# DLRM tower: reordering the end of the batch pipeline, with a separate pair buffer and a chunk-by-chunk first layer for the last batch

A Trainium2 kernel in raw Bass, reviewed for correctness before it was run.

## The reference

~~~python
import numpy as np
import jax
import jax.numpy as jnp
def _softmax(x, axis=-1):
    return jax.nn.softmax(x, axis=axis)
def _gelu(x):
    return jax.nn.gelu(x, approximate=True)
def _silu(x):
    return jax.nn.silu(x)
def _sigmoid(x):
    return jax.nn.sigmoid(x)
def _layernorm(x, axis=-1, eps=1e-05):
    m = jnp.mean(x, axis=axis, keepdims=True)
    v = jnp.var(x, axis=axis, keepdims=True)
    return (x - m) / jnp.sqrt(v + eps)
def _scatter_add(tgt, idx, src, axis=0):
    return tgt.at[idx].add(src)
def _segment_sum(src, seg, n):
    return jax.ops.segment_sum(src, seg, n)
kernel_name = 'mk_dlrm_tower_d1_rec_r8_8a7ec1'
def setup_inputs(seed: int=0):
    np.random.seed(seed)
    _w = jnp.asarray
    def _rec_inputs():
        import jax
        import jax.numpy as jnp
        _tk = jax.random.key(seed)
        ids = jnp.stack([jax.random.randint(jax.random.fold_in(_tk, 200 + f), (2048,), 0, v, jnp.int32) for f, v in enumerate([1000, 12500, 1250, 1000, 12500, 1250, 1250, 1250, 125000, 1000, 1250, 12500, 12500, 12500, 1250, 1250, 12500, 1250, 1250, 12500, 1250, 1000, 12500, 1250, 1000, 1000])], axis=1)
        tbl_0 = 0.05 * jax.random.normal(jax.random.fold_in(_tk, 500 + 0), (1000, 128), jnp.float32)
        tbl_1 = 0.05 * jax.random.normal(jax.random.fold_in(_tk, 500 + 1), (12500, 128), jnp.float32)
        tbl_2 = 0.05 * jax.random.normal(jax.random.fold_in(_tk, 500 + 2), (1250, 128), jnp.float32)
        tbl_3 = 0.05 * jax.random.normal(jax.random.fold_in(_tk, 500 + 3), (1000, 128), jnp.float32)
        tbl_4 = 0.05 * jax.random.normal(jax.random.fold_in(_tk, 500 + 4), (12500, 128), jnp.float32)
        tbl_5 = 0.05 * jax.random.normal(jax.random.fold_in(_tk, 500 + 5), (1250, 128), jnp.float32)
        tbl_6 = 0.05 * jax.random.normal(jax.random.fold_in(_tk, 500 + 6), (1250, 128), jnp.float32)
        tbl_7 = 0.05 * jax.random.normal(jax.random.fold_in(_tk, 500 + 7), (1250, 128), jnp.float32)
        tbl_8 = 0.05 * jax.random.normal(jax.random.fold_in(_tk, 500 + 8), (125000, 128), jnp.float32)
        tbl_9 = 0.05 * jax.random.normal(jax.random.fold_in(_tk, 500 + 9), (1000, 128), jnp.float32)
        tbl_10 = 0.05 * jax.random.normal(jax.random.fold_in(_tk, 500 + 10), (1250, 128), jnp.float32)
        tbl_11 = 0.05 * jax.random.normal(jax.random.fold_in(_tk, 500 + 11), (12500, 128), jnp.float32)
        tbl_12 = 0.05 * jax.random.normal(jax.random.fold_in(_tk, 500 + 12), (12500, 128), jnp.float32)
        tbl_13 = 0.05 * jax.random.normal(jax.random.fold_in(_tk, 500 + 13), (12500, 128), jnp.float32)
        tbl_14 = 0.05 * jax.random.normal(jax.random.fold_in(_tk, 500 + 14), (1250, 128), jnp.float32)
        tbl_15 = 0.05 * jax.random.normal(jax.random.fold_in(_tk, 500 + 15), (1250, 128), jnp.float32)
        tbl_16 = 0.05 * jax.random.normal(jax.random.fold_in(_tk, 500 + 16), (12500, 128), jnp.float32)
        tbl_17 = 0.05 * jax.random.normal(jax.random.fold_in(_tk, 500 + 17), (1250, 128), jnp.float32)
        tbl_18 = 0.05 * jax.random.normal(jax.random.fold_in(_tk, 500 + 18), (1250, 128), jnp.float32)
        tbl_19 = 0.05 * jax.random.normal(jax.random.fold_in(_tk, 500 + 19), (12500, 128), jnp.float32)
        tbl_20 = 0.05 * jax.random.normal(jax.random.fold_in(_tk, 500 + 20), (1250, 128), jnp.float32)
        tbl_21 = 0.05 * jax.random.normal(jax.random.fold_in(_tk, 500 + 21), (1000, 128), jnp.float32)
        tbl_22 = 0.05 * jax.random.normal(jax.random.fold_in(_tk, 500 + 22), (12500, 128), jnp.float32)
        tbl_23 = 0.05 * jax.random.normal(jax.random.fold_in(_tk, 500 + 23), (1250, 128), jnp.float32)
        tbl_24 = 0.05 * jax.random.normal(jax.random.fold_in(_tk, 500 + 24), (1000, 128), jnp.float32)
        tbl_25 = 0.05 * jax.random.normal(jax.random.fold_in(_tk, 500 + 25), (1000, 128), jnp.float32)
        _rk = jax.random.fold_in(_tk, 7)
        r_dense_features = -0.000520686 + 1.00062 * jax.random.normal(jax.random.fold_in(_rk, 101), (2048, 128), jnp.float32)
        W_top1 = 0.0405887 * jax.random.normal(jax.random.fold_in(_tk, 801), (607, 512), jnp.float32)
        W_top2 = 0.0441942 * jax.random.normal(jax.random.fold_in(_tk, 802), (512, 256), jnp.float32)
        W_top3 = 0.0625 * jax.random.normal(jax.random.fold_in(_tk, 803), (256, 1), jnp.float32)
        b_top1 = jnp.zeros((512,), jnp.float32)
        b_top2 = jnp.zeros((256,), jnp.float32)
        return (r_dense_features, ids, tbl_0, tbl_1, tbl_2, tbl_3, tbl_4, tbl_5, tbl_6, tbl_7, tbl_8, tbl_9, tbl_10, tbl_11, tbl_12, tbl_13, tbl_14, tbl_15, tbl_16, tbl_17, tbl_18, tbl_19, tbl_20, tbl_21, tbl_22, tbl_23, tbl_24, tbl_25, W_top1, b_top1, W_top2, b_top2, W_top3)
    r_dense_features, ids, tbl_0, tbl_1, tbl_2, tbl_3, tbl_4, tbl_5, tbl_6, tbl_7, tbl_8, tbl_9, tbl_10, tbl_11, tbl_12, tbl_13, tbl_14, tbl_15, tbl_16, tbl_17, tbl_18, tbl_19, tbl_20, tbl_21, tbl_22, tbl_23, tbl_24, tbl_25, W_top1, b_top1, W_top2, b_top2, W_top3 = _rec_inputs()
    def _L0_rec_setup():
        import jax, jax.numpy as jnp
        import numpy as np
        F = 26
        N = F + 1
        _TRIU_I, _TRIU_J = np.triu_indices(N, k=1)
        key = jax.random.key(seed)
        k1, k2 = jax.random.split(key)
        B, D = (2048, 128)
        dense_features = jax.random.normal(k1, (B, D), dtype=jnp.float32)
        sparse_features = jax.random.normal(k2, (B, F, D), dtype=jnp.float32)
        return {'dense_features': dense_features, 'sparse_features': sparse_features}
    _L0_rec_all = _L0_rec_setup()
    _L0_rec_in = {k: v for k, v in _L0_rec_all.items() if k in ()}
    del _L0_rec_all
    return {'r_dense_features': r_dense_features, 'ids': ids, 'tbl_0': tbl_0, 'tbl_1': tbl_1, 'tbl_2': tbl_2, 'tbl_3': tbl_3, 'tbl_4': tbl_4, 'tbl_5': tbl_5, 'tbl_6': tbl_6, 'tbl_7': tbl_7, 'tbl_8': tbl_8, 'tbl_9': tbl_9, 'tbl_10': tbl_10, 'tbl_11': tbl_11, 'tbl_12': tbl_12, 'tbl_13': tbl_13, 'tbl_14': tbl_14, 'tbl_15': tbl_15, 'tbl_16': tbl_16, 'tbl_17': tbl_17, 'tbl_18': tbl_18, 'tbl_19': tbl_19, 'tbl_20': tbl_20, 'tbl_21': tbl_21, 'tbl_22': tbl_22, 'tbl_23': tbl_23, 'tbl_24': tbl_24, 'tbl_25': tbl_25, 'W_top1': W_top1, 'b_top1': b_top1, 'W_top2': W_top2, 'b_top2': b_top2, 'W_top3': W_top3}
def reference(r_dense_features, ids, tbl_0, tbl_1, tbl_2, tbl_3, tbl_4, tbl_5, tbl_6, tbl_7, tbl_8, tbl_9, tbl_10, tbl_11, tbl_12, tbl_13, tbl_14, tbl_15, tbl_16, tbl_17, tbl_18, tbl_19, tbl_20, tbl_21, tbl_22, tbl_23, tbl_24, tbl_25, W_top1, b_top1, W_top2, b_top2, W_top3):
    import jax
    import jax.numpy as jnp
    def _L0_rec_ref(dense_features, sparse_features):
        import jax, jax.numpy as jnp
        import numpy as np
        F = 26
        N = F + 1
        _TRIU_I, _TRIU_J = np.triu_indices(N, k=1)
        combined = jnp.concatenate([dense_features[:, None, :], sparse_features], axis=1)
        interactions = jnp.einsum('bnd,bmd->bnm', combined, combined)
        interactions_flat = interactions[:, _TRIU_I, _TRIU_J]
        return jnp.concatenate([dense_features, interactions_flat], axis=1)
    e = jnp.stack([tbl_0[ids[:, 0]], tbl_1[ids[:, 1]], tbl_2[ids[:, 2]], tbl_3[ids[:, 3]], tbl_4[ids[:, 4]], tbl_5[ids[:, 5]], tbl_6[ids[:, 6]], tbl_7[ids[:, 7]], tbl_8[ids[:, 8]], tbl_9[ids[:, 9]], tbl_10[ids[:, 10]], tbl_11[ids[:, 11]], tbl_12[ids[:, 12]], tbl_13[ids[:, 13]], tbl_14[ids[:, 14]], tbl_15[ids[:, 15]], tbl_16[ids[:, 16]], tbl_17[ids[:, 17]], tbl_18[ids[:, 18]], tbl_19[ids[:, 19]], tbl_20[ids[:, 20]], tbl_21[ids[:, 21]], tbl_22[ids[:, 22]], tbl_23[ids[:, 23]], tbl_24[ids[:, 24]], tbl_25[ids[:, 25]]], axis=1)
    z = _L0_rec_ref(r_dense_features, e)
    z = z.reshape(z.shape[0], -1)
    h = jnp.concatenate([z, r_dense_features], axis=1)
    h = jnp.maximum(h @ W_top1 + b_top1, 0.0)
    h = jnp.maximum(h @ W_top2 + b_top2, 0.0)
    y = h @ W_top3
    return y
_drawn_inputs = setup_inputs
def setup_inputs(seed=0):
    import zlib
    import numpy as np
    out = dict(_drawn_inputs(seed))
    spreads = {'b_top1': (0.0, 0.1), 'b_top2': (0.0, 0.1)}
    factors = {}
    for name, (base, spread) in spreads.items():
        noise = np.random.default_rng([zlib.crc32(name.encode()), seed]).standard_normal(out[name].shape)
        drawn = base * np.exp(spread * noise) if base else spread * noise
        out[name] = jnp.asarray(drawn.astype(out[name].dtype))
    for name, factor in factors.items():
        out[name] = (out[name] * factor).astype(out[name].dtype)
    return out
~~~

## The kernel before

This version passed the check below.

~~~python
import concourse.bass as bass
from concourse import mybir
from contextlib import ExitStack
TABLES = 26
def dlrm_tower(nc, dense, ids, tables, hot_ids, hot_tables, w_pair, w_dense, b1, w2, b2, w3, out):
    fp32 = mybir.dt.float32
    i32 = mybir.dt.int32
    ALU = mybir.AluOpType
    ACT = mybir.ActivationFunctionType
    fp32r = mybir.dt.float32r
    P = 128
    D = dense.shape[1]
    GATHERED, HOT = len(tables), len(hot_tables)
    NG = GATHERED + 1
    N = NG + HOT
    SLOTS = 2
    BATCH = SLOTS * P
    BATCHES = dense.shape[0] // BATCH
    LANES = 4
    GROUPS = P // LANES
    GC = LANES * N
    QF = 4
    CHUNKS = -(-NG // QF)
    CUTS = [NG * q // CHUNKS for q in range(CHUNKS + 1)]
    RG = 4
    ROUNDS = GROUPS // RG
    HALF = N // 2
    NW = N + HALF
    PAIR_N = 9
    PAIR_K = PAIR_N * HALF
    KP = N // PAIR_N
    RUN = SLOTS * GROUPS
    H1, H2 = w_dense.shape[1], w2.shape[1] // (w_dense.shape[1] // P)
    C1, C2 = H1 // P, H2 // P
    OUTS = C1 + C2
    MLP_BANKS = 3
    HOT_ROWS = hot_tables[0].shape[0]
    HC = -(-HOT_ROWS // P)
    HR = HOT_ROWS // HC
    HP = 2
    PAIRS = HOT // HP
    ROUNDS_AFTER = [[[0, 1], [2, 3, 4], [5, 6, 7], [], [], []],
                    [[], [], [0, 1, 2], [3, 4, 5], [6, 7], []]]
    LOOKUPS_AFTER = [[[], [], [], [0], [], [1]],
                     [[], [2], [], [], [], []]]
    LAYER1_AFTER, LAYER23_AFTER = 4, 5
    MARKS_AFTER = [[[(1, 4, 8)], [], [], [(2, 0, 3)], [(2, 3, 6)], [(2, 6, 8)]],
                   [[], [(0, 0, 2)], [(0, 2, 4)], [(0, 4, 6)], [(0, 6, 8)], [(1, 0, 4)]]]
    BUFFER = [0, 1, 0]
    LAST_USER = [1, 3, 2]
    assert CHUNKS == 6 and PAIRS == 3 and HC == 8 and HR * HC == HOT_ROWS and HOT == PAIRS * HP
    assert all(table.shape[0] == HOT_ROWS for table in hot_tables)
    def features(q):
        return range(CUTS[q], CUTS[q + 1])
    def chunk(i, t, q):
        return (i * SLOTS + t) * CHUNKS + q
    def layer1_of(i):
        return i * OUTS + C1
    def tiles(i, t):
        return i * SLOTS + t
    out_v = out.rearrange("b o -> o b")
    ctx = ExitStack()
    with ctx:
        def sb(name, shape, dt=fp32):
            return ctx.enter_context(nc.sbuf_tensor(name, shape, dt))
        def ps(name, shape):
            return ctx.enter_context(nc.psum_tensor(name, shape, fp32))
        def sem(name):
            return ctx.enter_context(nc.semaphore(name))
        raw_ids = sb("raw_ids", [P, SLOTS * BATCHES * GATHERED], i32)
        wrap = sb("wrap", [P, SLOTS * BATCHES * GATHERED], i32)
        rows_of = sb("rows_of", [P, GATHERED], i32)
        last_of = sb("last_of", [P, GATHERED], i32)
        index = sb("index", [P, SLOTS * BATCHES * GATHERED], i32)
        index_now = [sb(f"index_now{t}", [P, GATHERED], i32) for t in range(SLOTS)]
        ident = sb("ident", [P, P])
        x = [sb(f"x{t}", [P, NG, D]) for t in range(SLOTS)]
        x_t = [sb(f"x_t{t}", [D, P * N]) for t in range(SLOTS)]
        prod_store = sb("prod_store", [P, GC * SLOTS * GROUPS])
        prod = prod_store[0:GC, :].rearrange("p (c t g) -> p c t g", c=GC, t=SLOTS)
        hot_raw = prod_store[0:HR, 0:HOT * HC * D].rearrange("p (h x) -> p h x", h=HOT)
        hot_hi = sb("hot_hi", [HR, HOT, HC * D], fp32r)
        hot_lo = sb("hot_lo", [HR, HOT, HC * D], fp32r)
        hot_index_raw = x_t[0][0:HOT, 0:SLOTS * BATCHES * P].bitcast(i32)
        wrap_hot = x_t[1][0:HOT, 0:SLOTS * BATCHES * P].bitcast(i32)
        hot_index = sb("hot_index", [P, SLOTS * BATCHES * P], fp32r)
        pick_raw = sb("pick_raw", [P, HOT, P])
        pick = sb("pick", [P, HOT, P], fp32r)
        row_of = sb("row_of", [HR, HC], i32)
        row_number = sb("row_number", [HR, HC])
        marks = [sb(f"marks{b}", [HR, HC, HP * BATCH], fp32r) for b in range(2)]
        dense_new = sb("dense_new", [D, LANES, SLOTS, GROUPS])
        dense_t = sb("dense_t", [D, BATCH])
        pairs = sb("pairs", [PAIR_K, KP, LANES, RUN])
        w_pair_sb = sb("w_pair_sb", [PAIR_K, KP, H1])
        w_dense2 = sb("w_dense2", [D, 2, H1])
        w_dense_sb = sb("w_dense_sb", [D, H1])
        w2_sb = sb("w2_sb", [P, C1, H2])
        w3_sb = sb("w3_sb", [P, C2])
        b1_sb = sb("b1_sb", [P, C1])
        b2_sb = sb("b2_sb", [P, C2])
        h1 = sb("h1", [P, C1, BATCH])
        h2 = sb("h2", [P, C2, BATCH])
        y = sb("y", [1, BATCH])
        ps_t = [ps(f"ps_t{b}", [P, QF, P]) for b in range(2)]
        ps_g = [ps(f"ps_g{b}", [P, 512]) for b in range(2)]
        ps_h = [ps(f"ps_h{b}", [P, 512]) for b in range(MLP_BANKS)]
        ps_y = ps_h[2]
        ps_s = ps("ps_s", [P, HP * BATCH])
        scratch = nc.dram_tensor("scratch", (LANES, N + 1, NW, RUN), fp32, kind="Internal").ap()
        ids_in = sem("ids_in")
        index_ready = sem("index_ready")
        index_step = sem("index_step")
        ident_step = sem("ident_step")
        weights_in = sem("weights_in")
        w_summed = sem("w_summed")
        hot_ids_in = sem("hot_ids_in")
        hot_in = sem("hot_in")
        hot_hi_ready = sem("hot_hi_ready")
        hot_lo_ready = sem("hot_lo_ready")
        rows_numbered = sem("rows_numbered")
        pick_ready = sem("pick_ready")
        hot_step = sem("hot_step")
        spread_done = sem("spread_done")
        marks_ready = sem("marks_ready")
        marks_read = sem("marks_read")
        hot_taken = sem("hot_taken")
        dense_in = [sem(f"dense_in{t}") for t in range(SLOTS)]
        gathered = [[sem(f"gathered{t}_{q}") for q in range(CHUNKS)] for t in range(SLOTS)]
        transposed = sem("transposed")
        x_t_ready = sem("x_t_ready")
        dense_moved = sem("dense_moved")
        rounds_done = sem("rounds_done")
        prod_ready = sem("prod_ready")
        scratch_out = sem("scratch_out")
        pairs_in = sem("pairs_in")
        hidden_done = sem("hidden_done")
        hidden_ready = sem("hidden_ready")
        y_done = sem("y_done")
        y_ready = sem("y_ready")
        y_out = sem("y_out")
        block = ctx.enter_context(nc.Block())
        @block.sync
        def _(sp):
            def load_dense(i, t):
                row = (i * SLOTS + t) * P
                sp.dma_start(x[t][:, 0, :], dense[bass.ds(row, P), :]).then_inc(dense_in[t], 16)
            def turn_pairs(i):
                sp.wait_ge(prod_ready, (i + 1) * SLOTS * ROUNDS)
                for s in range(LANES):
                    own = prod[s * N:(s + 1) * N, s * N:(s + 1) * N, :, :].rearrange("n m t g -> n m (t g)")
                    sp.dma_start(scratch[s, 0:N, 0:N, :], own).then_inc(scratch_out, 16)
                    sp.dma_start(scratch[s, 0:N, N:NW, :], own[:, 0:HALF, :]).then_inc(scratch_out, 16)
                sp.wait_ge(scratch_out, (i + 1) * 2 * LANES * 16)
            def load_pairs(i):
                flat = scratch.rearrange("s n m r -> s (n m) r")
                for k in range(KP):
                    for s in range(LANES):
                        at = k * PAIR_N * (NW + 1) + 1
                        rows = flat[s, at:at + PAIR_N * (NW + 1), :].rearrange(
                            "(n m) r -> n m r", m=NW + 1)[:, 0:HALF, :]
                        sp.dma_start(pairs[:, k, s, :], rows).then_inc(pairs_in, 16)
            def store_y(i):
                sp.wait_ge(y_ready, i + 1)
                sp.dma_start(out_v[:, bass.ds(i * BATCH, BATCH)], y[:, :]).then_inc(y_out, 16)
            sp.dma_start(raw_ids[:, :], ids).then_inc(ids_in, 16)
            sp.dma_start(hot_index_raw[:, :], hot_ids).then_inc(hot_ids_in, 16)
            for t in range(SLOTS):
                load_dense(0, t)
            for h, table in enumerate(hot_tables):
                sp.dma_start(hot_raw[:, h, :], table.rearrange("(p c) d -> p (c d)", c=HC)).then_inc(hot_in, 16)
            sp.dma_start(w_dense2[:, :, :], w_dense.rearrange("(a p) h -> p a h", a=2)).then_inc(weights_in, 16)
            sp.dma_start(w_pair_sb[:, :, :], w_pair.rearrange("p (k h) -> p k h", k=KP)).then_inc(weights_in, 16)
            sp.dma_start(w2_sb[:, :, :], w2.rearrange("p (c h) -> p c h", c=C1)).then_inc(weights_in, 16)
            sp.dma_start(w3_sb[:, :], w3).then_inc(weights_in, 16)
            sp.dma_start(b1_sb[:, :], b1).then_inc(weights_in, 16)
            sp.dma_start(b2_sb[:, :], b2).then_inc(weights_in, 16)
            for t in range(SLOTS):
                sp.wait_ge(transposed, chunk(0, t, 0) + 1)
                load_dense(1, t)
            def batch_turn(i, first=False, last=False):
                if not last:
                    sp.wait_ge(transposed, chunk(i, 0, 0) + 1)
                    load_dense(i + 1, 0)
                turn_pairs(i - 1)
                if not first:
                    sp.wait_ge(hidden_done, layer1_of(i - 2))
                load_pairs(i - 1)
                if not last:
                    sp.wait_ge(transposed, chunk(i, 1, 0) + 1)
                    load_dense(i + 1, 1)
                store_y(i - 1)
            batch_turn(1, first=True)
            with sp.Fori(2, BATCHES - 1) as i:
                batch_turn(i)
            batch_turn(BATCHES - 1, last=True)
            batch_turn(BATCHES, last=True)
            sp.wait_ge(y_out, BATCHES * 16)
        @block.gpsimd
        def _(pool):
            nc.gpsimd.memset(ident[:, :], 0.0).then_inc(ident_step, 1)
            pool.wait_ge(ident_step, 1)
            nc.gpsimd.affine_select(out=ident[:, :], in_=ident[:, :], compare_op=ALU.not_equal, fill=1.0,
                                    base=0, pattern=[[-1, P]], channel_multiplier=1).then_inc(ident_step, 1)
            nc.gpsimd.iota(row_of[:, :], pattern=[[1, HC]], base=0, channel_multiplier=HC).then_inc(rows_numbered, 1)
            nc.gpsimd.memset(pick_raw[:, :, :], 0.0).then_inc(ident_step, 1)
            pool.wait_ge(ident_step, 3)
            nc.gpsimd.affine_select(out=pick_raw[:, :, :], in_=pick_raw[:, :, :], compare_op=ALU.not_equal,
                                    fill=1.0, base=0, pattern=[[-1, HOT], [0, P]],
                                    channel_multiplier=1).then_inc(ident_step, 1)
            def gather_tile(i, t, refill):
                pool.wait_ge(index_ready, tiles(i, t) + 1)
                for q in range(CHUNKS):
                    if refill:
                        pool.wait_ge(transposed, chunk(i - 1, t, q) + 1)
                    pool.wait_ge(ident_step, 2)
                    for n in features(q):
                        if n > 0:
                            pool.indirect_dma_start(
                                out=x[t][:, n, :], out_offset=None, in_=tables[n - 1],
                                in_offset=bass.IndirectOffsetOnAxis(ap=index_now[t][:, n - 1:n], axis=0),
                            ).then_inc(gathered[t][q], 16)
            for t in range(SLOTS):
                gather_tile(0, t, refill=False)
            with pool.Fori(1, BATCHES) as i:
                for t in range(SLOTS):
                    gather_tile(i, t, refill=True)
        @block.vector
        def _(dve):
            for n, table in enumerate(tables):
                nc.vector.memset(rows_of[:, n:n + 1], table.shape[0])
                last = nc.vector.memset(last_of[:, n:n + 1], table.shape[0] - 1)
            last.then_inc(index_step, 1)
            nc.vector.memset(hot_index[:, :].bitcast(fp32), 0.0).then_inc(hot_step, 1)
            dve.wait_ge(ids_in, 16)
            dve.wait_ge(index_step, 1)
            per_tile = [P, SLOTS * BATCHES, GATHERED]
            tiled = lambda a: a[:, :].rearrange("p (t f) -> p t f", f=GATHERED)
            sizes = rows_of[:, :].rearrange("p (o f) -> p o f", o=1).broadcast_to(per_tile)
            lasts = last_of[:, :].rearrange("p (o f) -> p o f", o=1).broadcast_to(per_tile)
            nc.vector.scalar_tensor_tensor(out=tiled(wrap), in0=tiled(raw_ids), scalar=0.0, in1=sizes,
                                           op0=ALU.is_lt, op1=ALU.mult).then_inc(index_step, 1)
            dve.wait_ge(index_step, 2)
            nc.vector.tensor_tensor(wrap[:, :], wrap[:, :], raw_ids[:, :], ALU.add).then_inc(index_step, 1)
            dve.wait_ge(index_step, 3)
            nc.vector.scalar_tensor_tensor(out=tiled(index), in0=tiled(wrap), scalar=0.0, in1=lasts,
                                           op0=ALU.max, op1=ALU.min).then_inc(index_step, 1)
            dve.wait_ge(index_step, 4)
            def hand_index(i, t):
                at = (i * SLOTS + t) * GATHERED
                nc.vector.tensor_copy(index_now[t][:, :], index[:, bass.ds(at, GATHERED)]).then_inc(index_ready, 1)
            for t in range(SLOTS):
                hand_index(0, t)
            dve.wait_ge(hot_ids_in, 16)
            hot_wrap = wrap_hot
            nc.vector.tensor_scalar(hot_wrap, hot_index_raw[:, :], 0.0, float(HOT_ROWS), ALU.is_lt,
                                    ALU.mult).then_inc(hot_step, 1)
            dve.wait_ge(hot_step, 2)
            nc.vector.tensor_tensor(hot_wrap, hot_wrap, hot_index_raw[:, :], ALU.add).then_inc(hot_step, 1)
            dve.wait_ge(hot_step, 3)
            nc.vector.tensor_scalar(hot_index[0:HOT, :], hot_wrap, 0.0, float(HOT_ROWS - 1), ALU.max,
                                    ALU.min).then_inc(pick_ready, 1)
            dve.wait_ge(ident_step, 4)
            nc.vector.tensor_copy(pick[:, :, :], pick_raw[:, :, :]).then_inc(pick_ready, 1)
            dve.wait_ge(rows_numbered, 1)
            nc.vector.tensor_copy(row_number[:, :], row_of[:, :]).then_inc(hot_step, 1)
            dve.wait_ge(hot_step, 4)
            def make_marks(j, pair, c0, c1, free=True):
                if c0 == 0:
                    dve.wait_ge(spread_done, j + 1)
                for c in range(c0, c1):
                    if free:
                        dve.wait_ge(marks_read, (j - LAST_USER[pair]) * HC + c + 1)
                    nc.vector.tensor_scalar(marks[BUFFER[pair]][:, c, :], ps_s[0:HR, :], row_number[:, c:c + 1], None,
                                            ALU.is_equal).then_inc(marks_ready, 1)
            make_marks(0, 0, 0, HC, free=False)
            make_marks(1, 1, 0, HC, free=False)
            for h in range(HOT):
                dve.wait_ge(hot_hi_ready, h + 1)
                nc.vector.tensor_tensor(hot_lo[:, h, :], hot_raw[:, h, :], hot_hi[:, h, :],
                                        ALU.subtract).then_inc(hot_lo_ready, 1)
            dve.wait_ge(weights_in, 96)
            nc.vector.tensor_tensor(w_dense_sb[:, :], w_dense2[:, 0, :], w_dense2[:, 1, :],
                                    ALU.add).then_inc(w_summed, 1)
            def take_chunk(i, t, q, first):
                dve.wait_ge(transposed, chunk(i, t, q) + 1)
                bank = ps_t[(t * CHUNKS + q) % 2]
                fs = features(q)
                if q == 0:
                    if not first:
                        dve.wait_ge(rounds_done, (tiles(i, t) - 1) * ROUNDS)
                        if t == 0:
                            if not isinstance(i, int) or i >= 2:
                                dve.wait_ge(hidden_done, layer1_of(i - 2))
                            nc.vector.tensor_copy(dense_t[:, :], dense_new[:, :, :, :].rearrange(
                                "p s t g -> p (s t g)")).then_inc(dense_moved, 1)
                            dve.wait_ge(dense_moved, i)
                    nc.vector.tensor_copy(dense_new[:, :, t, :],
                                          bank[:, 0, :].rearrange("p (g s) -> p s g", s=LANES))
                nc.vector.tensor_copy(
                    x_t[t][:, :].rearrange("p (b n) -> p n b", n=N)[:, fs.start:fs.stop, :],
                    bank[:, 0:len(fs), :]).then_inc(x_t_ready, 1)
            def take_batch(i, first=False, last=False):
                for t in range(SLOTS):
                    for q in range(CHUNKS):
                        take_chunk(i, t, q, first)
                        for pair, c0, c1 in MARKS_AFTER[t][q]:
                            if t == 1 and not last:
                                make_marks((i + 1) * PAIRS + pair, pair, c0, c1)
                            if t == 0 and not (first and pair == 1):
                                make_marks(i * PAIRS + pair, pair, c0, c1)
                    if not last:
                        hand_index(i + 1, t)
            take_batch(0, first=True)
            take_batch(1)
            with dve.Fori(2, BATCHES - 1) as i:
                take_batch(i)
            take_batch(BATCHES - 1, last=True)
            dve.wait_ge(hidden_done, layer1_of(BATCHES - 2))
            dve.wait_ge(x_t_ready, chunk(BATCHES, 0, 0))
            nc.vector.tensor_copy(dense_t[:, :], dense_new[:, :, :, :].rearrange(
                "p s t g -> p (s t g)")).then_inc(dense_moved, 1)
        @block.tensor
        def _(pe):
            def transpose_chunk(i, t, q, first):
                fs = features(q)
                gathers = len(fs) - (q == 0)
                if q == 0:
                    pe.wait_ge(dense_in[t], (i + 1) * 16)
                pe.wait_ge(gathered[t][q], (i + 1) * 16 * gathers)
                if not (first and t == 0 and q < 2):
                    pe.wait_ge(x_t_ready, chunk(i, t, q) - 1)
                bank = ps_t[(t * CHUNKS + q) % 2]
                for j, n in enumerate(fs):
                    last = nc.tensor.transpose(bank[:, j, :], x[t][:, n, :], ident[:, :])
                last.then_inc(transposed, 1)
            def product_round(i, t, r, first):
                if r == 0:
                    pe.wait_ge(x_t_ready, chunk(i, t, CHUNKS))
                    pe.wait_ge(hot_taken, (i + 1) * PAIRS)
                if not (first and t == 0 and r < 2):
                    pe.wait_ge(prod_ready, tiles(i, t) * ROUNDS + r - 1)
                for k in range(RG):
                    at = (r * RG + k) * GC
                    group = x_t[t][:, at:at + GC]
                    last = nc.tensor.matmul(ps_g[r % 2][0:GC, k * GC:(k + 1) * GC], group, group,
                                            start=True, stop=True)
                last.then_inc(rounds_done, 1)
            def spread(j, i, pair):
                if not (isinstance(j, int) and j == 0):
                    pe.wait_ge(marks_ready, j * HC)
                for k in range(HP):
                    last = nc.tensor.matmul(ps_s[:, k * BATCH:(k + 1) * BATCH], pick[:, pair * HP + k, :],
                                            hot_index[:, bass.ds(i * BATCH, BATCH)], start=True, stop=True)
                last.then_inc(spread_done, 1)
            def lookup(j, i, pair, first):
                bank = ps_g[pair % 2]
                if pair == 2:
                    pe.wait_ge(hot_taken, j - 1)
                elif not first:
                    pe.wait_ge(prod_ready, i * SLOTS * ROUNDS)
                for k in range(HP):
                    h = pair * HP + k
                    if first:
                        pe.wait_ge(hot_hi_ready, h + 1)
                        pe.wait_ge(hot_lo_ready, h + 1)
                    for c in range(HC):
                        if k == 0:
                            pe.wait_ge(marks_ready, j * HC + c + 1)
                        for part in (hot_hi, hot_lo):
                            last = nc.tensor.matmul(bank[:, k * BATCH:(k + 1) * BATCH],
                                                    part[:, h, c * D:(c + 1) * D],
                                                    marks[BUFFER[pair]][:, c, k * BATCH:(k + 1) * BATCH],
                                                    start=(c == 0 and part is hot_hi),
                                                    stop=(c == HC - 1 and part is hot_lo))
                        if k == HP - 1:
                            last.then_inc(marks_read, 1)
            def hidden_bank(i, k, first):
                if not (first and k < MLP_BANKS):
                    pe.wait_ge(hidden_ready, i * OUTS + k - MLP_BANKS + 1)
                if k == 2 and not first:
                    pe.wait_ge(y_ready, i)
                return ps_h[k % MLP_BANKS][:, 0:BATCH]
            def layer1(i, first):
                pe.wait_ge(dense_moved, i + 1)
                pe.wait_ge(pairs_in, (i + 1) * KP * LANES * 16)
                for c in range(C1):
                    bank = hidden_bank(i, c, first)
                    nc.tensor.matmul(bank, w_dense_sb[:, c * P:(c + 1) * P], dense_t[:, :],
                                     start=True, stop=False)
                    for k in range(KP):
                        last = nc.tensor.matmul(bank, w_pair_sb[:, k, c * P:(c + 1) * P],
                                                pairs[:, k, :, :].rearrange("p s r -> p (s r)"),
                                                start=False, stop=(k == KP - 1))
                    last.then_inc(hidden_done, 1)
            def layer2(i, first):
                pe.wait_ge(hidden_ready, i * OUTS + C1)
                for c in range(C2):
                    bank = hidden_bank(i, C1 + c, first)
                    for k in range(C1):
                        last = nc.tensor.matmul(bank, w2_sb[:, k, c * P:(c + 1) * P], h1[:, k, :],
                                                start=(k == 0), stop=(k == C1 - 1))
                    last.then_inc(hidden_done, 1)
            def layer3(i, first):
                pe.wait_ge(hidden_ready, (i + 1) * OUTS)
                for k in range(C2):
                    last = nc.tensor.matmul(ps_y[0:1, 0:BATCH], w3_sb[:, k:k + 1], h2[:, k, :],
                                            start=(k == 0), stop=(k == C2 - 1))
                last.then_inc(y_done, 1)
            def slot(i, t, transposes=True, products=True, mlp=True, last=False):
                first = isinstance(i, int) and i == 0
                for q in range(CHUNKS):
                    if transposes:
                        transpose_chunk(i, t, q, first)
                    if t == 1 and q == CHUNKS - 1 and not last:
                        spread((i + 1) * PAIRS + 1, i + 1, 1)
                    if products:
                        for r in ROUNDS_AFTER[t][q]:
                            if t == 0:
                                product_round(i - 1, SLOTS - 1, r, False)
                            else:
                                product_round(i, t - 1, r, first)
                    if transposes:
                        for pair in LOOKUPS_AFTER[t][q]:
                            lookup(i * PAIRS + pair, i, pair, first)
                            if pair == 0:
                                spread(i * PAIRS + 2, i, 2)
                            if pair == 2 and not last:
                                spread((i + 1) * PAIRS, i + 1, 0)
                    if mlp and t == SLOTS - 1:
                        prior = isinstance(i, int) and i == 1
                        if q == LAYER1_AFTER:
                            layer1(i - 1, prior)
                        if q == LAYER23_AFTER:
                            layer2(i - 1, prior)
                            layer3(i - 1, prior)
            pe.wait_ge(pick_ready, 2)
            spread(0, 0, 0)
            spread(1, 0, 1)
            pe.wait_ge(ident_step, 2)
            slot(0, 0, products=False, mlp=False)
            slot(0, 1, mlp=False)
            pe.wait_ge(weights_in, 96)
            pe.wait_ge(w_summed, 1)
            slot(1, 0)
            slot(1, 1)
            with pe.Fori(2, BATCHES - 1) as i:
                slot(i, 0)
                slot(i, 1)
            slot(BATCHES - 1, 0)
            slot(BATCHES - 1, 1, last=True)
            slot(BATCHES, 0, transposes=False)
            layer1(BATCHES - 1, False)
            layer2(BATCHES - 1, False)
            layer3(BATCHES - 1, False)
        @block.scalar
        def _(act):
            def take_round(i, t, r, first):
                act.wait_ge(rounds_done, tiles(i, t) * ROUNDS + r + 1)
                if t == 0 and r == 0 and not first:
                    act.wait_ge(scratch_out, i * 2 * LANES * 16)
                nc.scalar.copy(prod[:, :, t, r * RG:(r + 1) * RG].rearrange("p c k -> p k c"),
                               ps_g[r % 2][0:GC, 0:RG * GC].rearrange("p (k c) -> p k c", k=RG)
                               ).then_inc(prod_ready, 1)
            def take_hidden(i, k):
                act.wait_ge(hidden_done, i * OUTS + k + 1)
                if k < C1:
                    to, bias = h1[:, k, :], b1_sb[:, k:k + 1]
                else:
                    to, bias = h2[:, k - C1, :], b2_sb[:, k - C1:k - C1 + 1]
                nc.scalar.activation(to, ps_h[k % MLP_BANKS][:, 0:BATCH], ACT.Relu,
                                     bias=bias).then_inc(hidden_ready, 1)
            def take_y(i, first):
                act.wait_ge(y_done, i + 1)
                if not first:
                    act.wait_ge(y_out, i * 16)
                nc.scalar.copy(y[:, :].rearrange("p (t g s) -> p s t g", s=LANES, g=GROUPS),
                               ps_y[0:1, 0:BATCH].rearrange("p (s t g) -> p s t g", s=LANES, g=GROUPS)
                               ).then_inc(y_ready, 1)
            def take_lookup(j, pair):
                act.wait_ge(marks_read, (j + 1) * HC)
                n = NG + pair * HP
                for t in range(SLOTS):
                    last = nc.scalar.copy(
                        x_t[t][:, :].rearrange("p (b n) -> p n b", n=N)[:, n:n + HP, :],
                        ps_g[pair % 2][:, :].rearrange("p (k t b) -> p t k b", k=HP, t=SLOTS)[:, t, :, :])
                last.then_inc(hot_taken, 1)
            def slot(i, t, products=True, lookups=True, mlp=True):
                first = isinstance(i, int) and i == 0
                for q in range(CHUNKS):
                    if products:
                        for r in ROUNDS_AFTER[t][q]:
                            if t == 0:
                                take_round(i - 1, SLOTS - 1, r, False)
                            else:
                                take_round(i, t - 1, r, first)
                    if lookups:
                        for pair in LOOKUPS_AFTER[t][q]:
                            take_lookup(i * PAIRS + pair, pair)
                    if mlp and t == SLOTS - 1:
                        if q == LAYER1_AFTER:
                            for k in range(C1):
                                take_hidden(i - 1, k)
                        if q == LAYER23_AFTER:
                            for k in range(C1, OUTS):
                                take_hidden(i - 1, k)
                            take_y(i - 1, isinstance(i, int) and i == 1)
            for h in range(HOT):
                act.wait_ge(hot_in, HOT * 16)
                nc.scalar.copy(hot_hi[:, h, :], hot_raw[:, h, :]).then_inc(hot_hi_ready, 1)
            act.wait_ge(weights_in, 96)
            slot(0, 0, products=False, mlp=False)
            act.wait_ge(hot_lo_ready, HOT)
            slot(0, 1, mlp=False)
            slot(1, 0)
            slot(1, 1)
            with act.Fori(2, BATCHES) as i:
                slot(i, 0)
                slot(i, 1)
            slot(BATCHES, 0, lookups=False)
            for k in range(OUTS):
                take_hidden(BATCHES - 1, k)
            take_y(BATCHES - 1, False)
def kernel(**inputs):
    import numpy as np
    import concourse.bacc as bacc
    from concourse.bass_utils import run_bass_kernel_spmd as run
    f32 = lambda name: np.ascontiguousarray(inputs[name])
    P, N = 128, TABLES + 1
    dense, ids = f32("r_dense_features"), f32("ids")
    w1, w2, w3 = f32("W_top1"), f32("W_top2"), f32("W_top3")
    D = dense.shape[1]
    pairs = N * (N - 1) // 2
    place = {}
    for a in range(N):
        for b in range(a + 1, N):
            place[a, b] = D + len(place)
    sizes = [inputs[f"tbl_{f}"].shape[0] for f in range(TABLES)]
    hot = [f for f in range(TABLES) if sizes[f] == min(sizes)]
    gathered = [f for f in range(TABLES) if f not in hot]
    column = [0] + [f + 1 for f in gathered + hot]
    around = [(column[n], column[(n + d) % N]) for n in range(N) for d in range(1, N // 2 + 1)]
    order = [place[min(pair), max(pair)] for pair in around]
    K = N // 9
    w_pair = w1[np.array(order)].reshape(K, pairs // K, -1).transpose(1, 0, 2).reshape(pairs // K, -1)
    w_dense = np.concatenate([w1[:D], w1[D + pairs:]])
    tall = lambda a: a.reshape(a.shape[0] // P, P, -1).transpose(1, 0, 2).reshape(P, -1)
    given = {"dense": dense, "ids": tall(ids[:, gathered]), "hot_ids": ids[:, hot].T}
    given |= {f"tbl_{f}": f32(f"tbl_{f}") for f in range(TABLES)}
    given |= {"w_pair": w_pair, "w_dense": w_dense, "b1": tall(f32("b_top1")), "w2": tall(w2),
              "b2": tall(f32("b_top2")), "w3": tall(w3)}
    nc = bacc.Bacc("TRN2", target_bir_lowering=False, num_devices=1)
    arrays, aps = {}, {}
    for name, a in given.items():
        arrays[name] = np.ascontiguousarray(a)
        aps[name] = nc.dram_tensor(name, a.shape, mybir.dt.from_np(a.dtype), kind="ExternalInput").ap()
    out = nc.dram_tensor("y_out", (dense.shape[0], 1), mybir.dt.float32, kind="ExternalOutput").ap()
    tables, hot_tables = [aps[f"tbl_{f}"] for f in gathered], [aps[f"tbl_{f}"] for f in hot]
    dlrm_tower(nc, aps["dense"], aps["ids"], tables, aps["hot_ids"], hot_tables, aps["w_pair"], aps["w_dense"], aps["b1"], aps["w2"],
               aps["b2"], aps["w3"], out)
    r = run(nc, [arrays], core_ids=[0])
    return r.results[0]["y_out"]
~~~

## The change

The change shortens the tail of the pipeline. The MLP of the second-last batch moves behind the last product rounds, so the last batch's Gram products and their turn through DRAM scratch start sooner. The last batch's pair features go into their own buffer `pairs_last`, with one semaphore per K chunk. Its first layer keeps four PSUM banks open and consumes each chunk as it lands, reading `dense_new` directly instead of copying it to `dense_t`.

~~~diff
--- before.py
+++ after.py
@@ -91,8 +91,9 @@
         marks = [sb(f"marks{b}", [HR, HC, HP * BATCH], fp32r) for b in range(2)]
         dense_new = sb("dense_new", [D, LANES, SLOTS, GROUPS])
         dense_t = sb("dense_t", [D, BATCH])
         pairs = sb("pairs", [PAIR_K, KP, LANES, RUN])
+        pairs_last = sb("pairs_last", [PAIR_K, KP, LANES, RUN])
         w_pair_sb = sb("w_pair_sb", [PAIR_K, KP, H1])
         w_dense2 = sb("w_dense2", [D, 2, H1])
         w_dense_sb = sb("w_dense_sb", [D, H1])
         w2_sb = sb("w2_sb", [P, C1, H2])
@@ -106,8 +107,9 @@
         ps_g = [ps(f"ps_g{b}", [P, 512]) for b in range(2)]
         ps_h = [ps(f"ps_h{b}", [P, 512]) for b in range(MLP_BANKS)]
         ps_y = ps_h[2]
         ps_s = ps("ps_s", [P, HP * BATCH])
+        ps_last = ps_h + [ps_s]
         scratch = nc.dram_tensor("scratch", (LANES, N + 1, NW, RUN), fp32, kind="Internal").ap()
         ids_in = sem("ids_in")
         index_ready = sem("index_ready")
         index_step = sem("index_step")
@@ -133,8 +135,9 @@
         rounds_done = sem("rounds_done")
         prod_ready = sem("prod_ready")
         scratch_out = sem("scratch_out")
         pairs_in = sem("pairs_in")
+        pairs_last_in = [sem(f"pairs_last_in{k}") for k in range(KP)]
         hidden_done = sem("hidden_done")
         hidden_ready = sem("hidden_ready")
         y_done = sem("y_done")
         y_ready = sem("y_ready")
@@ -151,16 +154,16 @@
                     own = prod[s * N:(s + 1) * N, s * N:(s + 1) * N, :, :].rearrange("n m t g -> n m (t g)")
                     sp.dma_start(scratch[s, 0:N, 0:N, :], own).then_inc(scratch_out, 16)
                     sp.dma_start(scratch[s, 0:N, N:NW, :], own[:, 0:HALF, :]).then_inc(scratch_out, 16)
                 sp.wait_ge(scratch_out, (i + 1) * 2 * LANES * 16)
-            def load_pairs(i):
+            def load_pairs(i, to, loaded):
                 flat = scratch.rearrange("s n m r -> s (n m) r")
                 for k in range(KP):
                     for s in range(LANES):
                         at = k * PAIR_N * (NW + 1) + 1
                         rows = flat[s, at:at + PAIR_N * (NW + 1), :].rearrange(
                             "(n m) r -> n m r", m=NW + 1)[:, 0:HALF, :]
-                        sp.dma_start(pairs[:, k, s, :], rows).then_inc(pairs_in, 16)
+                        sp.dma_start(to[:, k, s, :], rows).then_inc(loaded[k], 16)
             def store_y(i):
                 sp.wait_ge(y_ready, i + 1)
                 sp.dma_start(out_v[:, bass.ds(i * BATCH, BATCH)], y[:, :]).then_inc(y_out, 16)
             sp.dma_start(raw_ids[:, :], ids).then_inc(ids_in, 16)
@@ -184,18 +187,21 @@
                     load_dense(i + 1, 0)
                 turn_pairs(i - 1)
                 if not first:
                     sp.wait_ge(hidden_done, layer1_of(i - 2))
-                load_pairs(i - 1)
+                load_pairs(i - 1, pairs, [pairs_in] * KP)
                 if not last:
                     sp.wait_ge(transposed, chunk(i, 1, 0) + 1)
                     load_dense(i + 1, 1)
-                store_y(i - 1)
+                    store_y(i - 1)
             batch_turn(1, first=True)
             with sp.Fori(2, BATCHES - 1) as i:
                 batch_turn(i)
             batch_turn(BATCHES - 1, last=True)
-            batch_turn(BATCHES, last=True)
+            turn_pairs(BATCHES - 1)
+            load_pairs(BATCHES - 1, pairs_last, pairs_last_in)
+            store_y(BATCHES - 2)
+            store_y(BATCHES - 1)
             sp.wait_ge(y_out, BATCHES * 16)
         @block.gpsimd
         def _(pool):
             nc.gpsimd.memset(ident[:, :], 0.0).then_inc(ident_step, 1)
@@ -315,12 +321,8 @@
             take_batch(1)
             with dve.Fori(2, BATCHES - 1) as i:
                 take_batch(i)
             take_batch(BATCHES - 1, last=True)
-            dve.wait_ge(hidden_done, layer1_of(BATCHES - 2))
-            dve.wait_ge(x_t_ready, chunk(BATCHES, 0, 0))
-            nc.vector.tensor_copy(dense_t[:, :], dense_new[:, :, :, :].rearrange(
-                "p s t g -> p (s t g)")).then_inc(dense_moved, 1)
         @block.tensor
         def _(pe):
             def transpose_chunk(i, t, q, first):
                 fs = features(q)
@@ -392,8 +394,24 @@
                         last = nc.tensor.matmul(bank, w_pair_sb[:, k, c * P:(c + 1) * P],
                                                 pairs[:, k, :, :].rearrange("p s r -> p (s r)"),
                                                 start=False, stop=(k == KP - 1))
                     last.then_inc(hidden_done, 1)
+            def layer1_last(i):
+                pe.wait_ge(x_t_ready, chunk(i + 1, 0, 0))
+                pe.wait_ge(hidden_ready, i * OUTS)
+                pe.wait_ge(y_ready, i)
+                for c in range(C1):
+                    nc.tensor.matmul(ps_last[c][:, 0:BATCH], w_dense_sb[:, c * P:(c + 1) * P],
+                                     dense_new[:, :, :, :].rearrange("p s t g -> p (s t g)"),
+                                     start=True, stop=False)
+                for k in range(KP):
+                    pe.wait_ge(pairs_last_in[k], LANES * 16)
+                    for c in range(C1):
+                        last = nc.tensor.matmul(ps_last[c][:, 0:BATCH], w_pair_sb[:, k, c * P:(c + 1) * P],
+                                                pairs_last[:, k, :, :].rearrange("p s r -> p (s r)"),
+                                                start=False, stop=(k == KP - 1))
+                        if k == KP - 1:
+                            last.then_inc(hidden_done, 1)
             def layer2(i, first):
                 pe.wait_ge(hidden_ready, i * OUTS + C1)
                 for c in range(C2):
                     bank = hidden_bank(i, C1 + c, first)
@@ -447,11 +465,14 @@
             with pe.Fori(2, BATCHES - 1) as i:
                 slot(i, 0)
                 slot(i, 1)
             slot(BATCHES - 1, 0)
-            slot(BATCHES - 1, 1, last=True)
+            slot(BATCHES - 1, 1, mlp=False, last=True)
             slot(BATCHES, 0, transposes=False)
-            layer1(BATCHES - 1, False)
+            layer1(BATCHES - 2, False)
+            layer2(BATCHES - 2, False)
+            layer3(BATCHES - 2, False)
+            layer1_last(BATCHES - 1)
             layer2(BATCHES - 1, False)
             layer3(BATCHES - 1, False)
         @block.scalar
         def _(act):
@@ -461,15 +482,15 @@
                     act.wait_ge(scratch_out, i * 2 * LANES * 16)
                 nc.scalar.copy(prod[:, :, t, r * RG:(r + 1) * RG].rearrange("p c k -> p k c"),
                                ps_g[r % 2][0:GC, 0:RG * GC].rearrange("p (k c) -> p k c", k=RG)
                                ).then_inc(prod_ready, 1)
-            def take_hidden(i, k):
+            def take_hidden(i, k, banks=ps_h):
                 act.wait_ge(hidden_done, i * OUTS + k + 1)
                 if k < C1:
                     to, bias = h1[:, k, :], b1_sb[:, k:k + 1]
                 else:
                     to, bias = h2[:, k - C1, :], b2_sb[:, k - C1:k - C1 + 1]
-                nc.scalar.activation(to, ps_h[k % MLP_BANKS][:, 0:BATCH], ACT.Relu,
+                nc.scalar.activation(to, banks[k % len(banks)][:, 0:BATCH], ACT.Relu,
                                      bias=bias).then_inc(hidden_ready, 1)
             def take_y(i, first):
                 act.wait_ge(y_done, i + 1)
                 if not first:
@@ -513,13 +534,20 @@
             act.wait_ge(hot_lo_ready, HOT)
             slot(0, 1, mlp=False)
             slot(1, 0)
             slot(1, 1)
-            with act.Fori(2, BATCHES) as i:
+            with act.Fori(2, BATCHES - 1) as i:
                 slot(i, 0)
                 slot(i, 1)
+            slot(BATCHES - 1, 0)
+            slot(BATCHES - 1, 1, mlp=False)
             slot(BATCHES, 0, lookups=False)
             for k in range(OUTS):
+                take_hidden(BATCHES - 2, k)
+            take_y(BATCHES - 2, False)
+            for k in range(C1):
+                take_hidden(BATCHES - 1, k, ps_last)
+            for k in range(C1, OUTS):
                 take_hidden(BATCHES - 1, k)
             take_y(BATCHES - 1, False)
 def kernel(**inputs):
     import numpy as np
~~~

## The check

The check is the build for the chip, then a run in the instruction-level simulator with its race detector on. The run must end, and the outputs must be finite and agree with the reference within bounds. The ways it can end:

A. it passes
B. a data race: two accesses to the same memory (SBUF, PSUM or DRAM) that nothing orders, a PSUM bank conflict among them
C. a semaphore race: a wait that different increments can meet, or an increment or clear that is not ordered with a wait and can change what the wait sees
D. deadlock or hang: instructions wait on each other for ever, whether the build finds the cycle, the simulator stops, or the run times out
E. NaN or inf turns up in an output or on the way
F. wrong values: finite, but they differ from the reference by more than the check allows
G. a read of memory that was never written or still holds another tile's data, or an access out of bounds
H. the build refuses the kernel: no space, an operand or instruction that the hardware rules do not allow, or a check of the builder such as low-precision accumulation
I. the chip stops the program with an error

## The review, before the run

Constants: BATCHES=8, SLOTS=2, CHUNKS=6, ROUNDS=8, LANES=4, KP=3, C1=4, C2=2, OUTS=6, NG=21, N=27.

**Space.** The SBUF tensors sum to about 209,568 bytes per partition, including 3,072 for `pairs_last`. About 212,992 are usable on trn2, so they fit. PSUM stays at eight banks because `ps_last` only aliases `ps_h` and `ps_s`. Three more semaphores are harmless.

**PSUM in `layer1_last(7)`.**
- `hidden_ready >= 42` and `y_ready >= 7` free the three `ps_h` banks, including `ps_y`.
- `ps_s` was last written by `spread(23)`, and DVE read it for marks 23. PE has already waited for `marks_ready` 192 in `lookup(23)`, so that read is closed.
- Each of the four open groups has its own bank, so no `start=True` clears another group's bits.

**Counts.**
- `layer1(6)` and `layer2(6)` take `hidden_done` to 42, and `layer1_last` adds 43 to 46.
- `take_hidden(7, k, ps_last)` waits for 43 to 46 and picks bank `k % 4`, which matches.
- `layer2(7)` waits for `hidden_ready` 46 and reuses banks 1 and 2, already read by then.
- Each `pairs_last_in[k]` receives 4 × 16 = 64, which is exactly the wait.
- The ACT and PE loops both run 2 to 6, with the MLP for batches 1 to 5. Batches 6 and 7 follow once on each engine.

**Dense operand.** `dense_t` holds batch 6 from `take_chunk(7, 0, 0)`, and `dense_moved` reaches 7 as `layer1(6)` needs. Nothing overwrites it later. `dense_new` is complete at `x_t_ready` 96. Its layout is the same `(s t g)`.

**h1, h2, y.** `take_hidden(7, ...)` waits for `hidden_done` values that follow `layer2(6)` and `layer3(6)` in PE order. `take_y(7)` waits for `y_out` 112, which is `store_y(6)`.

**Deadlock.** SP issues `turn_pairs(7)` and `load_pairs(7)` before `store_y(6)`. The last products they need come from `slot(8, 0)`, which precedes `layer1(6)` on PE. No cycle appears.

**DRAM `scratch`: the least trustworthy place.** `turn_pairs(i)` overwrites the whole used area that `load_pairs(i - 1)` reads. No wait in `turn_pairs` names `pairs_in`.

In the old version the order came indirectly. `store_y(i - 1)` stood between the two and waited for `y_ready >= i`. That follows `layer1(i - 1)`, which waits for `pairs_in >= i * 192`.

The change moves `store_y(i - 1)` under `if not last`. SP now runs `load_pairs(6, pairs, ...)` in `batch_turn(BATCHES - 1, last=True)`. It then goes straight to `turn_pairs(BATCHES - 1)`, whose only wait before its writes is `prod_ready >= 128`.

Could `prod_ready` 128 imply that the load has landed?
- ACT reaches it through `take_round(7, 1, 7)`. ACT's scratch wait is `scratch_out >= 7 * 128`, which covers only `turn_pairs(6)`'s writes.
- PE reaches those rounds in `slot(8, 0)`. `layer1(6)`, the only waiter for `pairs_in` 1344, now comes after it.
- DVE's latest related wait is `hidden_done` 34, which covers `load_pairs(5)` only.

So no chain links the twelve reads of `load_pairs(6)` to the eight writes of `turn_pairs(7)`. The rows read, `scratch[s, n, n+1 .. n+13, :]`, all lie inside the rows written.

Sharing the SP queue does not help. The Trainium skill's page "DMA: Bandwidth & Descriptors" says the completion semaphore is the ordering a kernel author has, and that nothing orders DMAs across the 16 engines. In practice the reads probably finish first, during `slot(7, 1)`, so values may come out right, but a happens-before detector should still report the pair. A `sp.wait_ge(pairs_in, (BATCHES - 1) * KP * LANES * 16)` before the final `turn_pairs` would close it.

The remaining doubt is whether the detector treats a read followed by a write on one DMA queue as ordered.

Chances: A 21%, B 69%, C 1%, D 2%, E 0.5%, F 2%, G 1%, H 3%, I 0.5%.

Forecast: B

## The result

The version failed with a data race.

~~~text
RaceCondition: Single-core race (core 0)
WRITE(scratch) without proper synchronization with prior op READ(scratch) that updates pairs_in to 1168, but this WRITE only waited on pairs_in >= 1152. Both are SDMA packets (numbered per (queue, engine) ring, over the whole run, in the order their producers registered them): prior is packets on HWDGE queue of SP (qSPDynamicHW) engines 0,1,2,3,4,5,6,7,8 (#164 on engine 0); current is packets on HWDGE queue of SP (qSPDynamicHW) engines 0,1,2,3,4,5,6,7,8 (#176 on engine 0): the two DMAs spray these bytes over their engines differently (or the simulator does not know which engine moves which byt [cut]
Prior Instruction I-195 :  SP DMACopy wait:S[hidden_done]>=34 out=[dt.float32@pairs_set:[[768, 117], [1, 1], [1, 64]]] in=[dt.float32@scratch_set+64:[[2624, 9], [64, 13], [1, 64]]] queue=qSPDynamicHW mode=Copy oob_is_err=True cce_op=AluOpType.bypass single_packet=False ant_dge_precooked=False  update:S[pairs_in]+=16
Current Instruction I-208 :  SP DMACopy wait:S[prod_ready]>=128 out=[dt.float32@scratch_set:[[2560, 27], [1, 1728]]] in=[dt.float32@prod_store_set:[[6912, 27], [1, 1728]]] queue=qSPDynamicHW mode=Copy oob_is_err=True cce_op=AluOpType.bypass single_packet=False ant_dge_precooked=True  update:S[scratch_out]+=16
~~~

## The repair

A later version passed the same check. Against the failing version:

~~~diff
--- before.py
+++ after.py
@@ -148,7 +148,9 @@
             def load_dense(i, t):
                 row = (i * SLOTS + t) * P
                 sp.dma_start(x[t][:, 0, :], dense[bass.ds(row, P), :]).then_inc(dense_in[t], 16)
-            def turn_pairs(i):
+            def turn_pairs(i, first=False):
+                if not first:
+                    sp.wait_ge(pairs_in, i * KP * LANES * 16)
                 sp.wait_ge(prod_ready, (i + 1) * SLOTS * ROUNDS)
                 for s in range(LANES):
                     own = prod[s * N:(s + 1) * N, s * N:(s + 1) * N, :, :].rearrange("n m t g -> n m (t g)")
@@ -185,7 +187,7 @@
                 if not last:
                     sp.wait_ge(transposed, chunk(i, 0, 0) + 1)
                     load_dense(i + 1, 0)
-                turn_pairs(i - 1)
+                turn_pairs(i - 1, first)
                 if not first:
                     sp.wait_ge(hidden_done, layer1_of(i - 2))
                 load_pairs(i - 1, pairs, [pairs_in] * KP)
~~~

## Which parts matter

Each of these was run through the same check:

- only the part of the repair at lines 151 to 151 (from `def turn_pairs(i):`) of the failing version: passed the check

## Why

The fault is a read of `scratch` followed by a write of it with nothing between them that waits for the read to finish. On SP, `load_pairs(6, ...)` in `batch_turn(BATCHES - 1, last=True)` starts twelve DMAs out of `scratch`. The next SP lines are the new `turn_pairs(BATCHES - 1)`, which overwrites the same rows. Its only wait before writing is `sp.wait_ge(prod_ready, (i + 1) * SLOTS * ROUNDS)`.

Before the change, `store_y(i - 1)` stood between those two steps on every trip. It waited for `y_ready`, and so for `layer3(6)`. That comes after `layer1(6)`, whose line `pe.wait_ge(pairs_in, (i + 1) * KP * LANES * 16)` holds until the load has landed. On PE, `layer1(6)` also stood in `slot(7, 1)`, ahead of the rounds that bring `prod_ready` to 128, so that count gave the same order a second time. The change removed both links. It moved `store_y(i - 1)` under `if not last`, and it put `layer1(BATCHES - 2, False)` after `slot(BATCHES, 0, transposes=False)` on PE. PE and ACT can therefore bring `prod_ready` to 128 without ever waiting for the last `pairs_in` count.

The message's numbers follow from the code:

- One batch adds 3 × 4 × 16 = 192 to `pairs_in`. Six batches make 1152, and the first DMA of `load_pairs(6)` makes it 1168.
- The prior instruction's `wait:S[hidden_done]>=34` is `layer1_of(5)` = 5 × 6 + 4. `layer1(5)` waited for `pairs_in` 1152, so that is the most SP can know.
- The read's offset of 64 is row `at` = 1 times `RUN` = 64, so k = 0 and s = 0. Its step of 2624 is 41 × 64.
- The write carries `wait:S[prod_ready]>=128`, which is (7 + 1) × 16. Its 27 × 1728 elements at offset 0 are the s = 0 store of columns 0 to 26.

The two overlap: the read's row n = 0 takes columns 1 to 13, and the write covers columns 0 to 26.

The repair adds `sp.wait_ge(pairs_in, i * KP * LANES * 16)` at the head of `turn_pairs`. For i = 7 the value is 1344, the sum of every increment issued to `pairs_in` by then. All twelve reads must therefore have completed before the first write is issued. This is a wait on the completion of the very reads at risk, so it cures the race. It adds no cycle, because SP has already issued those reads.

The run of parts decides what is needed: the hunk at `def turn_pairs(i):` alone passed. The second hunk, `turn_pairs(i - 1, first)`, has no part in the cure. Without it the first call waits for `pairs_in >= 0`, which always holds. On the middle trips the new wait repeats an order that `store_y` already gave.

The evidence does not show whether any output value was wrong in the failing version, since the run stopped at the race. The end of the tool's sentence on how the bytes are sprayed over the engines is cut off.

## On a chip

It could do harm: the skill page on DMA says that nothing orders DMAs across the engines and that a completion semaphore is the ordering available, so the write could replace batch 6's products before they were read, and that batch's outputs would be wrong. By the code, ACT's sixteen copies of the last batch's rounds come between the end of `turn_pairs(6)`, after which SP issues the reads, and the write, so the reads probably finish first in most runs. No chip run is shown.

## The review in hindsight

The review was right in letter and cause. The deciding step was to ask what had ordered the two steps before the change: "In the old version the order came indirectly." It then checked ACT, PE and DVE for another chain and found "DVE's latest related wait is `hidden_done` 34, which covers `load_pairs(5)` only." The same 34 stands in the tool's prior instruction, and it accounts for the 1152.

The wait it proposed, `sp.wait_ge(pairs_in, (BATCHES - 1) * KP * LANES * 16)`, comes to 1344, the value the repair reaches on the last call.

One doubt was left open that could have been narrowed: whether a read and then a write on one queue count as ordered. By the DMA page's rule for the number of engines, both transfers use nine. The read's DRAM side has 9 rows and the write's has 27, so an even split would give an engine one row of the read and three of the write. Most of the same bytes would then fall on different engines, where nothing orders them. Its remark that the reads "probably finish first" is an estimate that no run confirms.

## What to carry to other kernels

When work is moved to shorten a pipeline's tail, list the orderings that the moved waits gave to other buffers as a side effect. A wait on an output store, or the place of a consumer in another engine's program, may be what proves that an earlier load has landed. Before a DMA overwrites a buffer, find a wait whose value covers the full completion count of the last read of it, check that no later DMA on that semaphore can make up the count, and compute the value for the final trip. Issue order on one queue is no substitute where the two DMAs spray the shared bytes over their engines differently, since those engines finish independently.
